# A change to a kernel

A Trainium2 kernel in Tile. Each change is traced through the code before it is run; then its result is given, and at the end why.

## The inputs

From the reference program:

~~~python
kernel_name = 'mk_conv_attn_hybrid_d2_conv_nchw256_68f6f3'
~~~

The reference program's inputs, by name, type and shape:

~~~text
x: float32 [2, 256, 64, 64]
L0_conv_W_in: float32 [256, 512]
L0_conv_conv_w: float32 [256, 4]
L0_conv_conv_b: float32 [256]
L0_conv_W_x: float32 [256, 48]
L0_conv_W_dt: float32 [16, 256]
L0_conv_b_dt: float32 [256]
L0_conv_A_log: float32 [256, 16]
L0_conv_D: float32 [256]
L0_conv_W_out: float32 [256, 256]
L1_attn_ln_gamma: float32 [256]
L1_attn_ln_beta: float32 [256]
L1_attn_f_in_proj_w: float32 [1024, 256]
L1_attn_f_conv_w: float32 [512, 1, 4]
L1_attn_f_conv_b: float32 [512]
L1_attn_f_x_proj_w: float32 [48, 512]
L1_attn_f_dt_proj_w: float32 [512, 16]
L1_attn_f_dt_proj_b: float32 [512]
L1_attn_f_A_log: float32 [512, 16]
L1_attn_f_D: float32 [512]
L1_attn_f_out_proj_w: float32 [256, 512]
L1_attn_b_in_proj_w: float32 [1024, 256]
L1_attn_b_conv_w: float32 [512, 1, 4]
L1_attn_b_conv_b: float32 [512]
L1_attn_b_x_proj_w: float32 [48, 512]
L1_attn_b_dt_proj_w: float32 [512, 16]
L1_attn_b_dt_proj_b: float32 [512]
L1_attn_b_A_log: float32 [512, 16]
L1_attn_b_D: float32 [512]
L1_attn_b_out_proj_w: float32 [256, 512]
L1_ffn_Wr: float32 [256, 8]
L1_ffn_br: float32 [8]
L1_ffn_W1: float32 [8, 256, 256]
L1_ffn_b1: float32 [8, 256]
L1_ffn_g1: float32 [8, 256]
L1_ffn_be1: float32 [8, 256]
L1_ffn_m1: float32 [8, 256]
L1_ffn_v1: float32 [8, 256]
L1_ffn_W2: float32 [8, 256, 256]
L1_ffn_b2: float32 [8, 256]
L1_ffn_g2: float32 [8, 256]
L1_ffn_be2: float32 [8, 256]
L1_ffn_m2: float32 [8, 256]
L1_ffn_v2: float32 [8, 256]
L1_ffn_Wo: float32 [8, 256, 256]
L1_ffn_bo: float32 [8, 256]
~~~

## The kernel

This version passes the check below. Parts that the changes do not touch are left out, as marked.

~~~python
from contextlib import ExitStack
import concourse.bass as bass
import concourse.tile as tile
from concourse import mybir
from concourse.masks import make_identity
from concourse._compat import with_exitstack
F32 = mybir.dt.float32
AF = mybir.ActivationFunctionType
ALU = mybir.AluOpType
AX = mybir.AxisListType
P = 128
NB, C, L = 2, 256, 4096
KC = C // P
T = 512
NCH = L // T
NS = 16
DTR = 16
# ... lines 18 to 39 stand in the diff
        self.at.setdefault((slot, queue), []).append(fn)
# ... lines 41 to 49 stand in the diff
    nc = tc.nc
    PSUM = bass.MemoryType.PSUM
    DRAM = bass.MemoryType.DRAM
    const = ctx.enter_context(tc.tile_pool(name="const", bufs=1))
    drp = ctx.enter_context(tc.tile_pool(name="drp", bufs=1, space=DRAM))
    ident = const.tile([P, P], F32, name="ident")
    make_identity(nc, ident)
    mean_w = const.tile([P, P], F32, name="mean_w")
    nc.vector.memset(mean_w, 1.0 / C)
    one_col = const.tile([P, 1], F32, name="one_col")
    nc.vector.memset(one_col, 1.0)
    eps5 = const.tile([P, 1], F32, name="eps5")
# ... lines 62 to 77 left out
    t_dram = [drp.tile([P, KC, L], F32, name=f"t_dram{b}") for b in range(NB)]
    n2_dram = [drp.tile([P, NCH, KC, T], F32, name=f"n2_dram{b}") for b in range(NB)]
    def rsqrt(dst, src, eps, scale=1.0):
        nc.scalar.activation(dst, src, AF.Ln, bias=eps, scale=scale)
        nc.scalar.activation(dst, dst, AF.Exp, scale=-0.5)
    def centred(pool, psp, x, tag):
        n = x.shape[2]
        ps = psp.tile([P, T], F32, tag="ps", name=f"mean_{tag}")
        for k in range(KC):
            nc.tensor.matmul(ps[:, :n], mean_w, x[:, k, :], start=(k == 0), stop=(k == KC - 1))
        cen = pool.tile([P, KC, T], F32, tag="cen", name=f"cen_{tag}")
# ... lines 89 to 92 left out
        nc.scalar.activation(sq, cen, AF.Square)
        var = psp.tile([P, T], F32, tag="ps", name=f"var_{tag}")
        for k in range(KC):
            nc.tensor.matmul(var, mean_w, sq[:, k, :], start=(k == 0), stop=(k == KC - 1))
        return cen, sq, var
    def over_channels(t):
        return t.rearrange("p (o t) -> p o t", o=1).to_broadcast([P, KC, T])
    with ExitStack() as st:
        wp = st.enter_context(tc.tile_pool(name="wp", bufs=1))
        wk = st.enter_context(tc.tile_pool(name="wk", bufs=1))
# ... lines 103 to 111 stand in the diff
        nc.sync.dma_start(one_row, a["one_row"])
        stack = const.tile([P, CG], F32, name="stack")
# ... lines 114 to 121 stand in the diff
        nc.vector.tensor_scalar(
            blk8, g16.rearrange("p (g o) -> p g o", o=1).to_broadcast([P, P // 8, 8]),
# ... lines 124 to 163 stand in the diff
            nc.vector.memset(job.xs[:, :, 0:3], 0.0)
        def stats_of(b):
            st6 = wp.tile([P, KC, NCH, nc.vector.BN_STATS_DIM], F32, tag="st6", name=f"st6_{b}")
            return st6
        def group_norm(st6, jobs_of, tag):
            mv = wk.tile([P, KC, 2], F32, tag="mv", name=f"mv_{tag}")
            for k in range(KC):
                nc.vector.bn_aggr(mv[:, k, :], st6[:, k, :, :].rearrange("p c s -> p (c s)"))
            mean, var = mv[:, :, 0], mv[:, :, 1]
            ps = psp.tile([P, T], F32, tag="ps", name=f"gm_{tag}")
            nc.tensor.matmul(ps[:, :KC], blk8, mean, start=True, stop=True)
            dm = wk.tile([P, KC], F32, tag="dm", name=f"dm_{tag}")
            nc.vector.tensor_tensor(dm, mean, ps[:, :KC], ALU.subtract)
            nc.vector.tensor_tensor(dm, dm, dm, ALU.mult)
            nc.vector.tensor_tensor(dm, dm, var, ALU.add)
            nc.tensor.matmul(ps[:, KC : 2 * KC], blk8, dm, start=True, stop=True)
            gs = wp.tile([P, KC], F32, tag="gn_s", name=f"gn_s_{tag}", bufs=2)
            rsqrt(gs, ps[:, KC : 2 * KC], eps5)
            gb = wp.tile([P, KC], F32, tag="gn_b", name=f"gn_b_{tag}", bufs=2)
            nc.vector.scalar_tensor_tensor(gb, ps[:, :KC], -1.0, gs, ALU.mult, ALU.mult)
            jobs_of.gs, jobs_of.gb = gs, gb
        l0 = dict(W_in=a["l0_W_in"], W_x=a["l0_W_x"], W_dt=a["l0_W_dt"], W_out=a["l0_W_out"], vec=a["l0_vec"])
# ... lines 186 to 198 stand in the diff
                ck["nx"] = wk.tile([P, KC, T], F32, tag="nx", name=f"nx_{tag}", bufs=2)
            if job.flip:
# ... lines 201 to 222 stand in the diff
                for k in range(KC):
                    nc.tensor.matmul(
                        ck["ps"], mean_w, ck["x"][:, k, :], start=(k == 0), stop=(k == KC - 1)
                    )
            def centre():
# ... lines 228 to 250 stand in the diff
                        ck["nx"][:, k, :], ck["cen"][:, k, :], AF.Identity,
                        bias=lngb[:, 1, k : k + 1], scale=lngb[:, 0, k : k + 1],
                    )
            def store():
# ... lines 255 to 263 stand in the diff
            ps = psp.tile([P, T], F32, tag="ps", name=name)
            for k in range(KC):
                rhs = ck["nx"][:, k, ::-1] if job.flip else ck["nx"][:, k, :]
                nc.tensor.matmul(
                    ps, job.w["in"][:, k, m * P : (m + 1) * P], rhs,
# ... lines 269 to 277 stand in the diff
                    ps[0] = in_proj(job, ck, j, f"xs_{tag}_{j}")
                def act():
# ... lines 280 to 315 stand in the diff
                    nc.scalar.activation(ck["dbc"], v["ps"], AF.Identity, bias=one_row)
                    ck["bc"] = bcd.tile([2, NS, T], F32, tag="bc", name=f"bcd_{tag}")
# ... lines 318 to 350 stand in the diff
                    v["ps"] = in_proj(job, ck, nj + j, f"z_{tag}_{j}")
# ... lines 352 to 393 stand in the diff
        nq = len(quads)
        bq, da, y = {}, {}, {}
        pending, wanted = [], []
        def at(g):
            i, jp, n = quads[g]
            return i, 2 * jp + n // SG, n % SG
        def load_states(i, h, sg):
            t = bcp.tile([P, T], F32, tag=f"bc{h}", name=f"bc{h}_{tags[i]}_{sg}", bufs=5)
            src = cks[i]["bc"][h, sg * SG : (sg + 1) * SG, :]
            nc.sync.dma_start(
                t, src.rearrange("s (o t) -> s o t", o=1).to_broadcast([SG, CG, T])
            )
            cks[i]["bc", h, sg] = t
        def load_rep(i, key, j):
            t = wk.tile([P, SG, T], F32, tag=f"r{key}", name=f"r{key}_{tags[i]}_{j}", bufs=2)
            src = cks[i]["rep", key, j].rearrange("(q c) t -> c q t", q=SG)
# ... lines 410 to 424 stand in the diff
            for p in list(pending):
                if p[0] <= slot and (p[1] if len(p[1]) > 1 else p[1][0]) in cks[p[3]]:
                    pending.remove(p)
                    p[2]()
        def want_b(*gs):
            wanted.extend(g for g in gs if g < nq)
            while wanted:
                i, j, sg = at(wanted[0])
                if ("bc", 0, sg) not in cks[i] or ("rxdt", j) not in cks[i]:
                    break
                emit_b(wanted.pop(0))
        def over_groups(t):
            return t.rearrange("p (o t) -> p o t", o=1).to_broadcast([P, SG, T])
        def emit_b(g):
            i, j, sg = at(g)
            ck = cks[i]
            bq[g] = bqp.tile([P, SG, T], F32, tag="bq", name=f"bq_{g}")
            nc.gpsimd.tensor_tensor(bq[g], ck["rxdt", j], over_groups(ck["bc", 0, sg]), ALU.mult)
        def emit_decay(g, h):
            if g >= nq or ("rdt", at(g)[1]) not in cks[at(g)[0]]:
                return
            i, j, sg = at(g)
            da[g, h] = ps_d.tile([P, 2, T], F32, tag="da", name=f"da_{g}_{h}")
            for k in range(2):
                q = 2 * h + k
                nc.scalar.activation(
                    da[g, h][:, k, :], cks[i]["rdt", j][:, q, :], AF.Exp,
                    scale=steps[i][0].w["a"][:, j, q * SG + sg : q * SG + sg + 1],
                )
        def emit_scan(g, h, k):
            i, j, sg = at(g)
            job, c = steps[i]
            d, q = da[g, h], 2 * h + k
            b = bq[g][:, q, :]
            nc.vector.tensor_tensor_scan(
                b if quads[g][2] in POOL_C else d[:, k, :], d[:, k, :], b,
                job.h[:, j, sg, q : q + 1] if c else 0.0, ALU.mult, ALU.add,
# ... lines 462 to 476 stand in the diff
        def emit_sum(g):
            i, j, sg = at(g)
            for q in range(SG):
                nc.tensor.matmul(
                    y[i, j][q * CG : (q + 1) * CG, :], stack, bq[g][:, q, :],
                    start=False, stop=(sg == SG - 1),
                )
        def emit_skip(i, j):
            y[i, j] = ps_y.tile([P, T], F32, tag="y", name=f"y_{i}_{j}")
            nc.tensor.matmul(
                y[i, j], steps[i][0].w["d"][:, j, :], cks[i]["xc", j], start=True, stop=False
            )
# ... lines 489 to 495 stand in the diff
            def load():
# ... lines 497 to 518 stand in the diff
            nc.sync.dma_start(
                t, a["x"][0].rearrange("(k p) (q l) -> p q k l", p=P, q=4)[:, q].rearrange("p k (h t) -> p k h t", h=2)
            )
            for k in range(KC):
# ... lines 523 to 631 stand in the diff
        ps_o = st.enter_context(tc.tile_pool(name="ps_o", bufs=1, space=PSUM))
        psp = st.enter_context(tc.tile_pool(name="psm", bufs=4, space=PSUM))
        wr = mw.tile([P, KC, E], F32, name="wr")
        nc.sync.dma_start(wr, a["Wr"].rearrange("(k p) e -> p k e", p=P))
# ... lines 636 to 639 left out
        bo = mw.tile([E, C], F32, name="bo")
# ... lines 641 to 656 left out
        of = mw.tile([P, 2, E, KC], F32, name="of")
# ... lines 658 to 662 left out
        def tokens(i):
            s = slice(i * T, (i + 1) * T)
            xs, ns = [], []
            for b in range(NB):
                x = mk.tile([P, KC, T], F32, tag="x", name=f"x_{i}{b}", bufs=4)
                nc.sync.dma_start(x, t_dram[b][:, :, s])
                cen, _, var = centred(mk, psp, x, f"m{i}{b}")
# ... lines 670 to 678 left out
            ps = psp.tile([P, q, E], F32, tag="ps", name=f"lg_{i}")
# ... lines 680 to 701 left out
            pt = psp.tile([P, T], F32, tag="ps", name=f"wt_{i}")
# ... lines 703 to 710 left out
                ps = psp.tile([P, T], F32, tag="ps", name=f"hp{l}_{tag}_{m}")
# ... lines 712 to 721 left out
        def prepare(i):
            xs, ns = tokens(i)
            return xs, ns, route(i, ns)
        ready = prepare(0)
        for i in range(NCH):
            xs, ns, wt = ready
# ... lines 728 to 733 left out
            for e in range(E):
                wps = psp.tile([P, T], F32, tag="ps", name=f"wb_{i}_{e}")
# ... lines 736 to 748 left out
                if e == E // 2 and i + 1 < NCH:
                    ready = prepare(i + 1)
            for b in range(NB):
                o = mk.tile([P, KC, T], F32, tag="o", name=f"o_{i}{b}")
                nc.vector.tensor_tensor(o, y[:, b], xs[b], ALU.add)
# ... lines 754 to 756 left out
def kernel(**inputs):
    import numpy as np
    import concourse.bacc as bacc
    from concourse.bass_utils import run_bass_kernel_spmd
    g = {k: np.asarray(v) for k, v in inputs.items()}
# ... lines 762 to 778 stand in the diff
        return o
    arrays = {"x": g["x"].reshape(NB, C, L)}
# ... lines 781 to 797 stand in the diff
    )
    ffn = {k[7:]: v for k, v in g.items() if k.startswith("L1_ffn_")}
    for k in ("Wr", "W1", "W2", "Wo", "bo"):
        arrays[k] = ffn[k]
    arrays["br"] = ffn["br"].reshape(1, E)
    bn = np.stack([np.stack([ffn[f"{n}{l}"] for n in ("b", "g", "be", "m", "v")]) for l in (1, 2)])
    arrays["bn"] = bn.reshape(2, 5, E, KC, P).transpose(4, 0, 1, 2, 3)
    arrays = {f"in_{k}": np.ascontiguousarray(v) for k, v in arrays.items()}
    nc = bacc.Bacc("TRN2", target_bir_lowering=False, num_devices=1)
    aps = {
        k[3:]: nc.dram_tensor(k, v.shape, mybir.dt.from_np(v.dtype), kind="ExternalInput").ap()
# ... lines 809 to 815 left out
~~~

## The check

Each version is built for the chip and then run in the instruction-level simulator with its race detector on. The run must end, and the outputs must be finite and agree with the reference within bounds. A version can fail by a data race, a semaphore race, a deadlock, NaN or inf, wrong values, a read of memory that it has not written, or a refusal by the build. The simulator fills memory that was never written with NaN and refuses most reads of bytes that still belong to an earlier tile. Tile gives a tile its slot at its first write; tiles of one tag take their slots in the order in which the code first writes them, while other ready work may be reordered; a deadlock over slots is found when the kernel is built. The race detector takes semaphore waits and drains, with what follows from them, as order. Queue order serves between TensorE's matmuls and transposes, except in the row-tile case below; on another engine it does not order a compute instruction's write after an earlier compute instruction's read, whatever the distance. It also counts as data races, when nothing orders them, two engines on one PSUM bank and 32-partition quadrant, reads included; two matmuls from different row tiles of one tiling mode into one bank and quadrant; and two Pool instructions in which different Q7 cores both read or both write the same 16 partitions, the cores being counted from each operand's start partition. A wait on an engine's compute instruction covers its earlier compute instructions. Most reads of SBUF or PSUM bytes last written under another tensor's name are refused, padding included.

## Change 1, to the kernel above

~~~diff
--- before.py
+++ after.py
@@ -18,22 +18,33 @@
 QN = 8
 SG = 4
 CG = P // SG
-POOL_C = {0: 2, 2: 4, 3: 5, 5: 7}
+POOL_C = (0, 2, 3, 5)
+SUMS = {
+    (0, 0): (-1,), (2, 0): (0, 1), (4, 0): (2,), (5, 0): (3,), (6, 1): (4,), (7, 0): (5, 6),
+}
 POOL_AT = {0: "b3", 1: "c0 b4 b5", 3: "c2 b6", 4: "c3 b7", 6: "c5 b8 b9", 7: "b10"}
-POOL_AT_2 = {**POOL_AT, 6: "c5 b8", 7: "b9 b10"}
+TILES = [(r, col, (col - r) % 2) for r, col in ((0, 0), (1, 1), (0, 1), (1, 0))]
+SLOTS = {
+    2: dict(xs=(-23, -22), conv=(-20,), dbc=-16, dt=(-14, -13), z=(-10, -9), out=(4, 5)),
+    4: dict(
+        xs=(-25, -24, -20, -19), conv=(-22, -17), dbc=-13, dt=(-11, -9, -7, -5), z=(-3, -2, 5, 6),
+        out=(3, 4),
+    ),
+}
+FIRST = -60
 E = 8
 V_CW, V_CB, V_DB, V_D, V_A = 0, 4, 5, 6, 7
 NV = V_A + NS
 M_B, M_G, M_BE, M_M, M_V = range(5)
 class Scan:
-    def __init__(self, params, w, din, batch, layer, flip):
+    def __init__(self, params, din, batch, layer, flip):
         self.params, self.din, self.nj = params, din, din // P
         self.batch, self.layer, self.flip = batch, layer, flip
-        self.w = w
     def cols(self, c):
         c = NCH - 1 - c if self.flip else c
         return slice(c * T, (c + 1) * T)
 class Slots:
+    QUEUES = ("sp", "pe", "act", "dve", "pool")
     def __init__(self):
         self.at = {}
     def put(self, slot, queue, fn):
@@ -41,9 +52,9 @@
     def run(self, slot, queue):
         for fn in self.at.pop((slot, queue), []):
             fn()
-    def drain(self, upto):
-        for slot in range(upto):
-            for queue in ("sp", "pe", "act", "dve", "pool"):
+    def run_all(self, first, end):
+        for slot in range(first, end):
+            for queue in self.QUEUES:
                 self.run(slot, queue)
 @with_exitstack
 def hybrid_kernel(ctx: ExitStack, tc: tile.TileContext, a: dict, out: bass.AP):
@@ -103,9 +114,9 @@
         bcp = st.enter_context(tc.tile_pool(name="bcp", bufs=4))
         bcd = st.enter_context(tc.tile_pool(name="bcd", bufs=2, space=DRAM))
         bqp = st.enter_context(tc.tile_pool(name="bqp", bufs=6))
-        ps_y = st.enter_context(tc.tile_pool(name="ps_y", bufs=2, space=PSUM))
+        ps_y = st.enter_context(tc.tile_pool(name="ps_y", bufs=1, space=PSUM))
         ps_d = st.enter_context(tc.tile_pool(name="ps_d", bufs=2, space=PSUM))
-        psp = st.enter_context(tc.tile_pool(name="psp", bufs=2, space=PSUM))
+        psp = st.enter_context(tc.tile_pool(name="psp", bufs=3, space=PSUM))
         lngb = const.tile([P, 2, KC], F32, name="lngb")
         nc.sync.dma_start(lngb, a["ln_gb"])
         one_row = const.tile([P, 1], F32, name="one_row")
@@ -114,8 +125,9 @@
         nc.vector.tensor_reduce(
             stack, ident.rearrange("p (s c) -> p c s", s=SG), AX.X, ALU.add
         )
-        half = const.tile([P, P], F32, name="half")
-        nc.vector.tensor_scalar(half, ident, 0.5, None, ALU.mult)
+        half = const.tile([P, P // 2], F32, name="half")
+        nc.vector.tensor_reduce(half, ident.rearrange("p (s c) -> p c s", s=2), AX.X, ALU.add)
+        nc.vector.tensor_scalar(half, half, 0.5, None, ALU.mult)
         blk8 = const.tile([P, P // 8, 8], F32, name="blk8")
         g16 = const.tile([P, P // 8], F32, name="g16")
         nc.vector.tensor_reduce(g16, ident.rearrange("p (g k) -> p g k", k=8), AX.X, ALU.add)
@@ -124,40 +136,44 @@
             1.0 / 8, None, ALU.mult,
         )
         blk8 = blk8.rearrange("p g k -> p (g k)")
-        def load_weights(job, tag, sl, last_skip):
-            nj, w = job.nj, job.w
+        sl = Slots()
+        def load_weights(job, tag, s0):
+            nj, w = job.nj, {}
+            job.w = w
             def load():
-                vec = wp.tile([P, nj, NV], F32, tag="vec", name=f"vec_{tag}", bufs=2)
-                nc.sync.dma_start(vec, job.params["vec"])
-                w["vec"] = vec
-                w["in"] = wp.tile([P, KC, 2 * job.din], F32, tag="w_in", name=f"w_in_{tag}")
-                nc.sync.dma_start(w["in"], job.params["W_in"].rearrange("(k p) n -> p k n", p=P))
+                w["vec"] = wp.tile([P, nj, NV], F32, tag="vec", name=f"vec_{tag}", bufs=2)
+                nc.sync.dma_start(w["vec"], job.params["vec"])
                 w["x"] = wp.tile([P, nj, P], F32, tag="w_x", name=f"w_x_{tag}")
                 nc.sync.dma_start(w["x"], job.params["W_x"].rearrange("(j p) n -> p j n", p=P))
                 w["dt"] = wp.tile([P, job.din], F32, tag="w_dt", name=f"w_dt_{tag}")
                 nc.sync.dma_start(w["dt"], job.params["W_dt"])
+            def load_in():
+                w["in"] = wp.tile([P, KC, 2 * job.din], F32, tag="w_in", name=f"w_in_{tag}")
+                nc.sync.dma_start(w["in"], job.params["W_in"].rearrange("(k p) n -> p k n", p=P))
+            def load_out():
+                w["out"] = wp.tile([P, nj, C], F32, tag="w_out", name=f"w_out_{tag}")
+                nc.sync.dma_start(w["out"], job.params["W_out"].rearrange("(j p) n -> p j n", p=P))
             def small():
                 w["cb"] = wp.tile([P, nj], F32, tag="w_cb", name=f"w_cb_{tag}", bufs=2)
                 nc.scalar.mul(w["cb"], w["vec"][:, :, V_CB], 0.5)
                 w["a"] = wp.tile([P, nj, NS], F32, tag="w_a", name=f"w_a_{tag}", bufs=2)
                 nc.scalar.activation(w["a"], w["vec"][:, :, V_A:], AF.Exp)
                 nc.scalar.mul(w["a"], w["a"], -1.0)
-                w["conv"] = wp.tile([P, nj, 4, P], F32, tag="w_conv", name=f"w_conv_{tag}")
-            def diagonals(j):
-                for k in range(4):
-                    nc.scalar.mul(w["conv"][:, j, k, :], half, w["vec"][:, j, V_CW + k : V_CW + k + 1])
+                w["conv"] = wp.tile([P, nj, 4, P // 2], F32, tag="w_conv", name=f"w_conv_{tag}")
+                for j in range(nj):
+                    for k in range(4):
+                        nc.scalar.mul(
+                            w["conv"][:, j, k, :], half, w["vec"][:, j, V_CW + k : V_CW + k + 1]
+                        )
             def skips():
                 w["d"] = wp.tile([P, nj, P], F32, tag="w_d", name=f"w_d_{tag}")
                 for j in range(nj):
                     nc.scalar.mul(w["d"][:, j, :], ident, w["vec"][:, j, V_D : V_D + 1])
-            sl.put(0, "sp", load)
-            sl.put(1, "act", small)
-            for j in range(nj):
-                sl.put(1 + j, "act", lambda j=j: diagonals(j))
-            sl.put(last_skip + 1, "act", skips)
-        def load_out(job, tag):
-            w = job.w["out"] = wp.tile([P, job.nj, C], F32, tag="w_out", name=f"w_out_{tag}")
-            nc.sync.dma_start(w, job.params["W_out"].rearrange("(j p) n -> p j n", p=P))
+            sl.put(s0 - 28, "sp", load)
+            sl.put(s0 - 26, "sp", load_in)
+            sl.put(s0 - 25, "act", small)
+            sl.put(s0 - 2, "act", skips)
+            sl.put(s0 + 6, "sp", load_out)
         def start_job(job, tag):
             job.h = wp.tile([P, job.nj, SG, SG], F32, tag="h_state", name=f"h_state_{tag}", bufs=2)
             job.xs = wk.tile([P, job.nj, T + 3], F32, tag="xs", name=f"xs_{tag}")
@@ -186,13 +202,14 @@
         lf, lb = (
             {k: a[f"{d}_{k}"] for k in ("W_in", "W_x", "W_dt", "W_out", "vec")} for d in "fb"
         )
-        kinds = [(l0, {}, 256, 0, False), (lf, {}, 512, 1, False), (lb, {}, 512, 1, True)]
-        jobs = [Scan(p, w, d, b, layer, flip) for p, w, d, layer, flip in kinds for b in range(NB)]
+        kinds = [(l0, 256, 0, False), (lf, 512, 1, False), (lb, 512, 1, True)]
+        jobs = [Scan(p, d, b, layer, flip) for b in range(NB) for p, d, layer, flip in kinds]
         steps = [(job, c) for job in jobs for c in range(NCH)]
+        starts = [sum(8 * job.nj for job, _ in steps[:i]) for i in range(len(steps) + 1)]
         cks = [{} for _ in steps]
         tags = [f"{n}_{c}" for n in range(len(jobs)) for c in range(NCH)]
-        def norm(i, s0, sl):
-            (job, c), ck, tag = steps[i], cks[i], tags[i]
+        def norm(i):
+            (job, c), ck, tag, s0 = steps[i], cks[i], tags[i], starts[i]
             s = job.cols(c)
             b = job.batch
             def alloc():
@@ -201,22 +218,22 @@
                 def load():
                     alloc()
                     nc.sync.dma_start(ck["nx"], n2_dram[b][:, NCH - 1 - c, :, :])
-                sl.put(s0, "sp", load)
+                sl.put(s0 - 29, "sp", load)
                 return
             def load_x():
-                alloc()
                 ck["x"] = wk.tile([P, KC, T], F32, tag="x", name=f"x_{tag}")
                 src = t_dram[b] if job.layer else a["x"][b].rearrange("(k p) l -> p k l", p=P)
                 nc.sync.dma_start(ck["x"], src[:, :, s])
-            sl.put(max(s0 - 4, 0), "sp", load_x)
             if job.layer == 0:
                 def scale():
+                    alloc()
                     for k in range(KC):
                         nc.scalar.activation(
                             ck["nx"][:, k, :], ck["x"][:, k, :], AF.Identity,
                             bias=job.gb[:, k : k + 1], scale=job.gs[:, k : k + 1],
                         )
-                sl.put(s0, "act", scale)
+                sl.put(s0 - 29, "sp", load_x)
+                sl.put(s0 - 25, "act", scale)
                 return
             def mean():
                 ck["ps"] = psp.tile([P, T], F32, tag="ps", name=f"mean_{tag}")
@@ -228,23 +245,23 @@
                 ck["cen"] = wk.tile([P, KC, T], F32, tag="cen", name=f"cen_{tag}")
                 nc.vector.tensor_tensor(ck["cen"], ck["x"], over_channels(ck["ps"]), ALU.subtract)
             def square():
-                ck["n1"] = wk.tile([P, KC, T], F32, tag="n1", name=f"n1_{tag}")
-                nc.scalar.activation(ck["n1"], ck["cen"], AF.Square)
+                alloc()
+                nc.scalar.activation(ck["nx"], ck["cen"], AF.Square)
             def variance():
                 ck["var"] = psp.tile([P, T], F32, tag="ps", name=f"var_{tag}")
                 for k in range(KC):
                     nc.tensor.matmul(
-                        ck["var"], mean_w, ck["n1"][:, k, :], start=(k == 0), stop=(k == KC - 1)
+                        ck["var"], mean_w, ck["nx"][:, k, :], start=(k == 0), stop=(k == KC - 1)
                     )
             def roots():
                 ck["r1"] = psp.tile([P, T], F32, tag="ps", name=f"r1_{tag}")
                 rsqrt(ck["r1"], ck["var"], eps5)
                 rsqrt(ck["var"], ck["var"], eps10, scale=1.0 + 1e-5)
             def divide():
-                nc.vector.tensor_tensor(ck["n1"], ck["cen"], over_channels(ck["r1"]), ALU.mult)
+                nc.vector.tensor_tensor(ck["nx"], ck["cen"], over_channels(ck["r1"]), ALU.mult)
                 nc.vector.tensor_tensor(ck["cen"], ck["cen"], over_channels(ck["var"]), ALU.mult)
             def add():
-                nc.gpsimd.tensor_tensor(ck["x"], ck["x"], ck["n1"], ALU.add)
+                nc.gpsimd.tensor_tensor(ck["x"], ck["x"], ck["nx"], ALU.add)
             def affine():
                 for k in range(KC):
                     nc.scalar.activation(
@@ -255,9 +272,9 @@
                 nc.sync.dma_start(n2_dram[b][:, c, :, :], ck["nx"])
                 nc.sync.dma_start(t_dram[b][:, :, s], ck["x"])
             for d, queue, fn in (
-                (0, "pe", mean), (1, "dve", centre), (2, "act", square), (3, "pe", variance),
-                (4, "act", roots), (5, "dve", divide), (6, "pool", add), (6, "act", affine),
-                (7, "sp", store),
+                (-46, "sp", load_x), (-42, "pe", mean), (-41, "dve", centre), (-40, "act", square),
+                (-39, "pe", variance), (-38, "act", roots), (-37, "dve", divide), (-37, "pool", add),
+                (-35, "act", affine), (-34, "sp", store),
             ):
                 sl.put(s0 + d, queue, fn)
         def in_proj(job, ck, m, name):
@@ -269,9 +286,9 @@
                     start=(k == 0), stop=(k == KC - 1),
                 )
             return ps
-        def prepare(i, s0, sl, rate=1):
-            (job, c), ck, tag = steps[i], cks[i], tags[i]
-            nj, w = job.nj, job.w
+        def prepare(i):
+            (job, c), ck, tag, s0 = steps[i], cks[i], tags[i], starts[i]
+            nj, at = job.nj, SLOTS[job.nj]
             def xs(j):
                 ps = {}
                 def pe():
@@ -280,36 +297,43 @@
                     if j == 0 and c:
                         nc.scalar.copy(job.xs[:, :, 0:3], job.xs[:, :, T : T + 3])
                     nc.scalar.copy(job.xs[:, j, 3:], ps[0])
-                return pe, act, None
-            def conv(j):
-                v = {}
+                return (0, "pe", pe), (1, "act", act)
+            def conv(jp):
+                v, th = {}, {}
                 def pe():
-                    v["ps"] = psp.tile([P, T], F32, tag="ps", name=f"conv_{tag}_{j}")
+                    for r in range(2):
+                        v[r] = psp.tile([P, T], F32, tag="ps", name=f"conv_{tag}_{jp}{r}")
                     for k in range(4):
-                        nc.tensor.matmul(
-                            v["ps"], w["conv"][:, j, k, :], job.xs[:, j, k : k + T],
-                            start=(k == 0), stop=(k == 3),
-                        )
-                def act():
-                    if j == 0:
+                        for r, col, j in TILES:
+                            rows = slice(64 * r, 64 * r + 64)
+                            nc.tensor.matmul(
+                                v[r][64 * col : 64 * col + 64, :], job.w["conv"][rows, 2 * jp + j, k, :],
+                                job.xs[rows, 2 * jp + j, k : k + T], start=(k == 0), stop=(k == 3),
+                            )
+                def act(r):
+                    if jp == 0 and r == 0:
                         nc.scalar.preload_act_table_set("exp_and_others")
-                    v["th"] = wk.tile([P, T], F32, tag="th", name=f"thx_{tag}_{j}", bufs=3)
-                    nc.scalar.activation(v["th"], v["ps"], AF.Tanh, bias=w["cb"][:, j : j + 1])
-                    nc.scalar.activation(v["th"], v["th"], AF.Identity, bias=one_col)
-                def dve():
+                    j = 2 * jp + r
+                    th[r] = wk.tile([P, T], F32, tag="th", name=f"thx_{tag}_{j}", bufs=4)
+                    nc.scalar.activation(th[r], v[r], AF.Tanh, bias=job.w["cb"][:, j : j + 1])
+                    nc.scalar.activation(th[r], th[r], AF.Identity, bias=one_col)
+                def dve(r):
+                    j = 2 * jp + r
                     ck["xc", j] = wk.tile([P, T], F32, tag="xc", name=f"xc_{tag}_{j}", bufs=6)
                     nc.vector.scalar_tensor_tensor(
-                        ck["xc", j], v["ps"], w["cb"][:, j : j + 1], v["th"], ALU.add, ALU.mult
-                    )
-                return pe, act, dve
+                        ck["xc", j], v[r], job.w["cb"][:, j : j + 1], th[r], ALU.add, ALU.mult
+                    )
+                return (
+                    (0, "pe", pe), (1, "act", lambda: act(0)), (2, "act", lambda: act(1)),
+                    (2, "dve", lambda: dve(0)), (3, "dve", lambda: dve(1)),
+                )
             def x_proj():
                 v = {}
                 def pe():
                     v["ps"] = psp.tile([P, T], F32, tag="ps", name=f"dbc_{tag}")
                     for j in range(nj):
                         nc.tensor.matmul(
-                            v["ps"], w["x"][:, j, :], ck["xc", j],
-                            start=(j == 0), stop=(j == nj - 1),
+                            v["ps"], job.w["x"][:, j, :], ck["xc", j], start=(j == 0), stop=(j == nj - 1)
                         )
                 def act():
                     ck["dbc"] = wk.tile([P, T], F32, tag="dbc", name=f"dbc_{tag}")
@@ -318,33 +342,35 @@
                     nc.sync.dma_start(
                         ck["bc"].rearrange("h s t -> (h s) t"), ck["dbc"][DTR + 1 : DTR + 1 + 2 * NS, :]
                     )
-                return pe, act, None
+                return (0, "pe", pe), (1, "act", act)
             def softplus(j):
                 v = {}
                 def pe():
                     v["ps"] = psp.tile([P, T], F32, tag="ps", name=f"dt_{tag}_{j}")
                     nc.tensor.matmul(
-                        v["ps"], w["dt"][:, j * P : (j + 1) * P], ck["dbc"], start=True, stop=True
+                        v["ps"], job.w["dt"][:, j * P : (j + 1) * P], ck["dbc"], start=True, stop=True
                     )
                 def act():
                     if j == 0:
                         nc.scalar.preload_act_table_set("natural_log_exp_and_others")
-                    v["th"] = wk.tile([P, T], F32, tag="th", name=f"sp_{tag}_{j}", bufs=3)
-                    nc.scalar.activation(v["th"], v["ps"], AF.Abs)
-                    nc.scalar.activation(v["th"], v["th"], AF.Exp, scale=-1.0)
-                    nc.scalar.activation(v["th"], v["th"], AF.Ln, bias=one_col)
+                    v["dt"] = wk.tile([P, T], F32, tag="th", name=f"sp_{tag}_{j}", bufs=4)
+                    nc.scalar.activation(v["dt"], v["ps"], AF.Abs)
+                    nc.scalar.activation(v["dt"], v["dt"], AF.Exp, scale=-1.0)
+                    nc.scalar.activation(v["dt"], v["dt"], AF.Ln, bias=one_col)
                 def dve():
-                    v["dt"] = wk.tile([P, T], F32, tag="dt", name=f"dt_{tag}_{j}", bufs=2)
-                    nc.vector.scalar_tensor_tensor(v["dt"], v["ps"], 0.0, v["th"], ALU.max, ALU.add)
+                    nc.vector.scalar_tensor_tensor(v["dt"], v["ps"], 0.0, v["dt"], ALU.max, ALU.add)
                 def pool():
-                    v["xdt"] = wk.tile([P, T], F32, tag="xdt", name=f"xdt_{tag}_{j}", bufs=2)
+                    v["xdt"] = wk.tile([P, T], F32, tag="xdt", name=f"xdt_{tag}_{j}", bufs=4)
                     nc.gpsimd.tensor_tensor(v["xdt"], v["dt"], ck["xc", j], ALU.mult)
                 def store(key):
                     d = ck["rep", key, j] = bcd.tile(
                         [P, T], F32, tag=f"{key}{j}", name=f"{key}d_{tag}_{j}"
                     )
                     nc.sync.dma_start(d, v[key])
-                return pe, act, dve, pool, lambda: store("dt"), lambda: store("xdt")
+                return (
+                    (0, "pe", pe), (1, "act", act), (2, "dve", dve), (2, "pool", pool),
+                    (3, "sp", lambda: store("dt")), (3, "sp", lambda: store("xdt")),
+                )
             def gate(j):
                 v = {}
                 def pe():
@@ -352,42 +378,29 @@
                 def act():
                     if j == 0:
                         nc.scalar.preload_act_table_set("exp_and_others")
-                    v["th"] = wk.tile([P, T], F32, tag="th", name=f"thz_{tag}_{j}", bufs=3)
+                    v["th"] = wk.tile([P, T], F32, tag="th", name=f"thz_{tag}_{j}", bufs=4)
                     nc.scalar.activation(v["th"], v["ps"], AF.Tanh, scale=0.5)
                 def dve():
-                    ck["sz", j] = wk.tile([P, T], F32, tag="sz", name=f"sz_{tag}_{j}", bufs=8)
+                    ck["sz", j] = wk.tile([P, T], F32, tag="sz", name=f"sz_{tag}_{j}", bufs=6)
                     nc.vector.scalar_tensor_tensor(
                         ck["sz", j], v["th"], 1.0, v["ps"], ALU.add, ALU.mult
                     )
-                return pe, act, dve
-            def put(s, fns):
-                queues = ((0, "pe"), (1, "act"), (2, "dve"), (2, "pool"), (3, "sp"), (4, "sp"))
-                for (d, queue), fn in zip(queues, fns):
-                    if fn is not None:
-                        sl.put(s + d, queue, fn)
+                return (0, "pe", pe), (1, "act", act), (2, "dve", dve)
+            def put(slot, work):
+                for d, queue, fn in work:
+                    sl.put(s0 + slot + d, queue, fn)
             if c == 0:
-                if "in" not in w:
-                    load_weights(job, tag, sl, 8 * steps[i - 1][0].nj - 7 if i else 4)
-                    s0 = max(s0, 4)
-                sl.put(s0, "act", lambda: start_job(job, tag))
-            if nj == 2 or rate == 2:
-                order = [f(j) for f in (xs, conv) for j in range(nj)]
-            else:
-                order = [xs(0), xs(1), conv(0), xs(2), conv(1), xs(3), conv(2), conv(3)]
-            for n, fns in enumerate(order):
-                put(s0 + n // rate, fns)
-            s0 += len(order) // rate
-            put(s0 + 2, x_proj())
-            s0 += 4
+                load_weights(job, tag, s0)
+                sl.put(s0 + at["xs"][0], "act", lambda: start_job(job, tag))
             for j in range(nj):
-                put(s0 + j // rate, softplus(j))
-            s0 += nj // rate
-            if i + 1 < len(steps):
-                norm(i + 1, s0, sl)
-                s0 += 6 if steps[i + 1][0].layer and not steps[i + 1][0].flip else 1
+                put(at["xs"][j], xs(j))
+                put(at["dt"][j], softplus(j))
+            for jp in range(nj // 2):
+                put(at["conv"][jp], conv(jp))
+            put(at["dbc"], x_proj())
+            early = nj == 2 and c == NCH - 1
             for j in range(nj):
-                put(s0 + j, gate(j))
-            return s0 + nj + 2
+                put(at["z"][j] - (2 if early else 0), gate(j))
         quads = [
             (i, jp, n) for i, (job, _) in enumerate(steps) for jp in range(job.nj // 2) for n in range(QN)
         ]
@@ -410,15 +423,14 @@
             for s in range(SG):
                 nc.sync.dma_start(t[s * CG : (s + 1) * CG], src)
             cks[i]["r" + key, j] = t
-        def load_later(i, slot):
-            nj = steps[i][0].nj
+        def load_later(i):
             for sg, (b, c) in enumerate(((-16, -16), (-13, -6), (-12, -1), (-9, 0))):
-                pending.append((slot + b, ("bc",), lambda sg=sg: load_states(i, 0, sg), i))
-                pending.append((slot + c, ("bc",), lambda sg=sg: load_states(i, 1, sg), i))
-            for j in range(nj):
+                pending.append((starts[i] + b, ("bc",), lambda sg=sg: load_states(i, 0, sg), i))
+                pending.append((starts[i] + c, ("bc",), lambda sg=sg: load_states(i, 1, sg), i))
+            for j in range(steps[i][0].nj):
                 for key, off in (("xdt", (-10, -12)[j % 2]), ("dt", -4)):
                     pending.append(
-                        (slot + 8 * j + off, ("rep", key, j), lambda j=j, key=key: load_rep(i, key, j), i)
+                        (starts[i] + 8 * j + off, ("rep", key, j), lambda j=j, key=key: load_rep(i, key, j), i)
                     )
             pending.sort(key=lambda p: p[0])
         def flush(slot):
@@ -462,15 +474,19 @@
             )
         def emit_times_c(g, h):
             i, j, sg = at(g)
-            d, two = da.pop((g, h)), slice(2 * h, 2 * h + 2)
+            d, two = da[g, h], slice(2 * h, 2 * h + 2)
             nc.vector.tensor_tensor(
                 bq[g][:, two, :], d,
                 cks[i]["bc", 1, sg].rearrange("p (o t) -> p o t", o=1).to_broadcast([P, 2, T]), ALU.mult,
             )
-            nc.vector.tensor_copy(steps[i][0].h[:, j, sg, two], d[:, :, T - 1])
-        def emit_carry(g):
+        def emit_carry(g, h):
             i, j, sg = at(g)
-            nc.scalar.copy(steps[i][0].h[:, j, sg, :], bq[g][:, :, T - 1])
+            if quads[g][2] not in POOL_C:
+                nc.scalar.copy(
+                    steps[i][0].h[:, j, sg, 2 * h : 2 * h + 2], da.pop((g, h))[:, :, T - 1]
+                )
+            elif h:
+                nc.scalar.copy(steps[i][0].h[:, j, sg, :], bq[g][:, :, T - 1])
         def emit_times_c_quad(g):
             i, j, sg = at(g)
             nc.gpsimd.tensor_tensor(bq[g], bq[g], over_groups(cks[i]["bc", 1, sg]), ALU.mult)
@@ -489,7 +505,7 @@
         def emit_gate(i, j):
             sz = cks[i]["sz", j]
             nc.vector.scalar_tensor_tensor(sz, y.pop((i, j)), 0.5, sz, ALU.mult, ALU.mult)
-        def finish(i, s0, sl):
+        def finish(i):
             (job, c), ck, tag = steps[i], cks[i], tags[i]
             s, b = job.cols(c), job.batch
             v = {}
@@ -497,22 +513,22 @@
                 v["x"] = wk.tile([P, KC, T], F32, tag="xr", name=f"xr_{tag}")
                 src = t_dram[b] if job.layer else a["x"][b].rearrange("(k p) l -> p k l", p=P)
                 nc.sync.dma_start(v["x"], src[:, :, s])
+            def over_time(m):
+                return v["x"][:, m, ::-1] if job.flip else v["x"][:, m, :]
             def project(m):
                 v[m] = psp.tile([P, T], F32, tag="ps", name=f"o_{tag}_{m}")
+                nc.tensor.matmul(v[m], ident, over_time(m), start=True, stop=False)
                 for j in range(job.nj):
                     nc.tensor.matmul(
                         v[m], job.w["out"][:, j, m * P : (m + 1) * P], ck["sz", j],
-                        start=(j == 0), stop=(j == job.nj - 1),
-                    )
-            def add(m):
-                x = v["x"][:, m, :]
-                x = x[:, ::-1] if job.flip else x
-                nc.vector.tensor_tensor(x, v[m], x, ALU.add)
-            sl.put(max(s0 - 3, 0), "sp", load)
-            for m in range(KC):
-                sl.put(s0 + m, "pe", lambda m=m: project(m))
-                sl.put(s0 + m + 2, "dve", lambda m=m: add(m))
-            sl.put(s0 + KC + 2, "sp", lambda: nc.sync.dma_start(t_dram[b][:, :, s], v["x"]))
+                        start=False, stop=(j == job.nj - 1),
+                    )
+            s0 = starts[i + 1]
+            sl.put(s0 - 3, "sp", load)
+            for m, slot in enumerate(SLOTS[job.nj]["out"]):
+                sl.put(s0 + slot, "pe", lambda m=m: project(m))
+                sl.put(s0 + slot + 1, "act", lambda m=m: nc.scalar.copy(over_time(m), v[m]))
+            sl.put(s0 + slot + 2, "sp", lambda: nc.sync.dma_start(t_dram[b][:, :, s], v["x"]))
         st6 = stats_of(0)
         for q in range(4):
             t = bqp.tile([P, KC, 2, T], F32, tag="bq", name=f"gx_{q}")
@@ -523,109 +539,70 @@
                 for h in range(2):
                     nc.vector.bn_stats(st6[:, k, 2 * q + h, :], t[:, k, h, :])
         group_norm(st6, jobs[0], "0")
-        sl = Slots()
-        norm(0, 4, sl)
-        sl.drain(20)
-        sl = Slots()
-        end = prepare(0, 0, sl)
-        sl.drain(end + 8)
-        load_later(0, 0)
+        for i in range(len(steps)):
+            norm(i)
+            prepare(i)
+            load_later(i)
+            finish(i)
+        st6 = stats_of(1)
+        def chunk_stats(n, s0):
+            v = {}
+            def load():
+                v["x"] = wk.tile([P, KC, T], F32, tag="cen", name=f"xst_{n}")
+                nc.sync.dma_start(
+                    v["x"], a["x"][1].rearrange("(k p) l -> p k l", p=P)[:, :, n * T : (n + 1) * T]
+                )
+            def stat():
+                for k in range(KC):
+                    nc.vector.bn_stats(st6[:, k, n, :], v["x"][:, k, :])
+            sl.put(s0, "sp", load)
+            sl.put(s0 + 4, "dve", stat)
+        for n in range(NCH):
+            chunk_stats(n, starts[2 * NCH + n // 2] + 16 * (n % 2))
+        sl.put(starts[2 * NCH + 5], "dve", lambda: group_norm(st6, jobs[len(jobs) // NB], "1"))
+        sl.run_all(FIRST, 0)
         flush(0)
         want_b(0, 1, 2)
         emit_decay(0, 0)
         in_order()
         done = []
-        st6 = None
-        for i, (job, c) in enumerate(steps):
-            sl = Slots()
-            np_ = job.nj // 2
-            wide = job.nj == 4
-            if job.w.get("out_of") is not job.params:
-                job.w["out_of"] = job.params
-                sl.put(8, "sp", lambda job=job, tag=tags[i]: load_out(job, tag))
-            if i:
-                finish(i - 1, 3 if wide else 5, sl)
-            if i + 1 < len(steps):
-                prepare(i + 1, 4 if wide else 0, sl, 1 if wide or steps[i + 1][0].nj == 2 else 2)
-            if i < 4:
-                def chunk_stats(k, c=c):
-                    v = {}
-                    def load():
-                        v["x"] = wk.tile([P, KC, T], F32, tag="cen", name=f"xst_{c}_{k}")
-                        nc.sync.dma_start(
-                            v["x"],
-                            a["x"][1].rearrange("(k p) l -> p k l", p=P)[:, :, (2 * c + k) * T : (2 * c + k + 1) * T],
-                        )
-                    def stat():
-                        for kk in range(KC):
-                            nc.vector.bn_stats(st6[:, kk, 2 * c + k, :], v["x"][:, kk, :])
-                    return load, stat
-                if i == 0:
-                    st6 = stats_of(1)
-                for k in range(2):
-                    load, stat = chunk_stats(k)
-                    sl.put(4 + 6 * k, "sp", load)
-                    sl.put(7 + 6 * k, "dve", stat)
-            if i == 5:
-                sl.put(15, "dve", lambda: group_norm(st6, jobs[1], "1"))
-            g0 = quads.index((i, 0, 0))
-            if i + 1 < len(steps):
-                load_later(i + 1, 2 * g0 + 2 * QN * np_)
-            for q in range(np_ * QN):
-                g = g0 + q
-                _, jp, n = quads[g]
-                for h in range(2):
-                    slot = 2 * q + h
-                    first = slot % (2 * QN)
-                    sl.run(slot, "sp")
-                    flush(2 * g0 + slot)
-                    if first in (2, 12) and done:
-                        emit_gate(*done.pop(0))
-                    if first in (1, 9):
-                        emit_skip(i, 2 * jp + first // 8)
-                    sl.run(slot, "pe")
-                    if h == 0:
-                        if g and (n - 1) % QN not in POOL_C:
-                            emit_sum(g - 1)
-                        for m, due in POOL_C.items():
-                            if due == n:
-                                emit_sum(g - n + m)
-                        if n in (0, 5) and g:
-                            done.append(at(g - 1 - n % 4)[:2])
-                    if h == 0 and n - 1 in POOL_C:
-                        emit_carry(g - 1)
-                    if h == 0:
-                        emit_decay(g, 1)
-                    else:
-                        emit_decay(g + 1, 0)
-                    sl.run(slot, "act")
-                    emit_scan(g, h, 0)
-                    sl.run(slot, "dve")
-                    emit_scan(g, h, 1)
-                    if n not in POOL_C:
-                        emit_times_c(g, h)
-                    if h == 0:
-                        for what in (POOL_AT if wide else POOL_AT_2).get(n, "").split():
-                            m = g - n + int(what[1:])
-                            if what[0] == "c":
-                                emit_times_c_quad(m)
-                            else:
-                                want_b(m)
-                    sl.run(slot, "pool")
+        for g in range(nq):
+            i, jp, n = quads[g]
+            for h in range(2):
+                slot = 2 * g + h
+                sl.run(slot, "sp")
+                flush(slot)
+                if (n, h) in ((1, 0), (6, 0)) and done:
+                    emit_gate(*done.pop(0))
+                if (n, h) in ((1, 1), (6, 1)):
+                    emit_skip(i, 2 * jp + n // SG)
+                sl.run(slot, "pe")
+                for m in SUMS.get((n, h), ()):
+                    if g - n + m >= 0:
+                        emit_sum(g - n + m)
+                if (n, h) in ((0, 0), (5, 0)) and g:
+                    done.append(at(g - 1 - n % 4)[:2])
+                if slot:
+                    emit_carry(*divmod(slot - 1, 2))
+                emit_decay(*divmod(slot + 1, 2))
+                sl.run(slot, "act")
+                emit_scan(g, h, 0)
+                sl.run(slot, "dve")
+                emit_scan(g, h, 1)
+                if n not in POOL_C:
+                    emit_times_c(g, h)
+                if h == 0:
+                    for what in POOL_AT.get(n, "").split():
+                        m = g - n + int(what[1:])
+                        if what[0] == "c":
+                            emit_times_c_quad(m)
+                        else:
+                            want_b(m)
+                sl.run(slot, "pool")
             in_order()
-            if sl.at or wanted:
-                sl.drain(64)
-                flush(2 * g + 2)
-                want_b()
-                if (g + 1, 0) not in da:
-                    emit_decay(g + 1, 0)
-        g = nq - 1
         emit_sum(g)
-        i = len(steps) - 1
         emit_gate(i, steps[i][0].nj - 1)
-        sl = Slots()
-        finish(i, 0, sl)
-        sl.drain(10)
+        sl.run_all(2 * nq, 2 * nq + 10)
     with ExitStack() as st:
         mw = st.enter_context(tc.tile_pool(name="mw", bufs=1))
         mk = st.enter_context(tc.tile_pool(name="mk", bufs=2))
@@ -762,17 +739,31 @@
     def parts(v):
         v = v.reshape(-1, P, *v.shape[1:])
         return np.ascontiguousarray(np.swapaxes(v, 0, 1))
+    def tiled(din):
+        o = np.empty(din, np.int64)
+        for jp in range(din // (2 * P)):
+            for r, col, j in TILES:
+                at, of = (2 * jp + r) * P + 64 * col, (2 * jp + j) * P + 64 * r
+                o[at : at + 64] = np.arange(of, of + 64)
+        return o
+    def z_last(w):
+        din = w.shape[1] // 2
+        return np.concatenate([w[:, :din], w[:, din:][:, tiled(din)]], axis=1)
     def vec(conv_w, conv_b, dt_b, D, A_log):
+        o = tiled(len(D))
+        conv_b, dt_b, D, A_log = conv_b[o], dt_b[o], D[o], A_log[o]
         cols = [conv_w.reshape(-1, 4), conv_b[:, None], dt_b[:, None], D[:, None]]
         nj = A_log.shape[0] // P
         decay = A_log.reshape(nj, SG, CG, NS // SG, SG).transpose(4, 2, 0, 1, 3).reshape(P, nj, NS)
         return np.concatenate([parts(np.concatenate(cols, axis=1)), decay], axis=2)
     def x_cols(w):
+        w = w[tiled(w.shape[0])]
         o = np.zeros((w.shape[0], P), w.dtype)
         o[:, :DTR] = w[:, :DTR]
         o[:, DTR + 1 : DTR + 1 + 2 * NS] = w[:, DTR:]
         return o
     def dt_rows(w, b):
+        w, b = w[:, tiled(w.shape[1])], b[tiled(w.shape[1])]
         o = np.zeros((P, w.shape[1]), w.dtype)
         o[:DTR] = w
         o[DTR] = b
@@ -781,17 +772,17 @@
     arrays["one_row"] = np.zeros((P, 1), np.float32)
     arrays["one_row"][DTR] = 1.0
     l0 = {k[8:]: v for k, v in g.items() if k.startswith("L0_conv_")}
-    arrays["l0_W_in"] = l0["W_in"]
-    arrays["l0_W_out"] = l0["W_out"]
+    arrays["l0_W_in"] = z_last(l0["W_in"])
+    arrays["l0_W_out"] = l0["W_out"][tiled(l0["W_out"].shape[0])]
     arrays["l0_W_x"] = x_cols(l0["W_x"])
     arrays["l0_W_dt"] = dt_rows(l0["W_dt"], l0["b_dt"])
     arrays["l0_vec"] = vec(l0["conv_w"], l0["conv_b"], l0["b_dt"], l0["D"], l0["A_log"])
     for d in "fb":
         l1 = {k[10:]: v for k, v in g.items() if k.startswith(f"L1_attn_{d}_")}
-        arrays[f"{d}_W_in"] = l1["in_proj_w"].T
+        arrays[f"{d}_W_in"] = z_last(l1["in_proj_w"].T)
         arrays[f"{d}_W_x"] = x_cols(l1["x_proj_w"].T)
         arrays[f"{d}_W_dt"] = dt_rows(l1["dt_proj_w"].T, l1["dt_proj_b"])
-        arrays[f"{d}_W_out"] = l1["out_proj_w"].T
+        arrays[f"{d}_W_out"] = l1["out_proj_w"].T[tiled(l1["out_proj_w"].shape[1])]
         arrays[f"{d}_vec"] = vec(l1["conv_w"], l1["conv_b"], l1["dt_proj_b"], l1["D"], l1["A_log"])
     arrays["ln_gb"] = np.stack(
         [parts(g["L1_attn_ln_gamma"]), parts(g["L1_attn_ln_beta"])], axis=1
~~~

### Trace

1. Hunks in order.
 - Constants: `POOL_C` becomes a tuple; `SUMS`, `TILES`, `SLOTS` and `FIRST` are new.
 - `Scan` loses `w`; `Slots.drain` becomes `run_all`.
 - PSUM: `ps_y` goes 2 to 1 and `psp` goes 2 to 3.
 - `half` becomes [128, 64]. `load_weights` takes absolute slots and makes a dict per job.
 - Job order becomes l0, lf, lb per batch. `starts` gives absolute slots.
 - `norm`: tag `n1` is gone, `nx` holds the squares, and loads and stages sit at offsets from `starts[i]`.
 - `prepare`: conv in 64x64 tiles, `th` with 4 bufs, `xdt` with 4, `sz` with 6, tag `dt` gone.
 - Carry moves to ACT. `finish` adds the residual through an `ident` matmul.
 - The main loop is flat over `g`.
 - The host permutes channels with `tiled`.

2. PSUM room. `ps_y` takes 1 bank, `ps_d` takes 2 tiles of 2 banks, and `psp` takes 3. The sum is 8 of 8 banks, so it fits.

3. Do conv's row tiles share a bank? The output is `v[r][64 * col : 64 * col + 64, :]`, with rows `64 * r`. Row tile 0 writes only `v[0]` and row tile 1 only `v[1]`. The Trainium skill on PSUM says a start flag clears bits per bank and written quadrants, so the two column halves, two quadrants each, stay independent over k = 0..3. Separate banks per `r` close this.

4. Is the channel permutation consistent? `TILES` is (0,0,0), (1,1,0), (0,1,1), (1,0,1). Tile 2jp+r, half col, receives channel (2jp+j)*128 + 64r + c. `tiled` sets `o[at : at + 64]` from exactly that `of`. Conv bias, dt bias, D, A_log, rows of W_x and W_out, columns of W_dt and the z columns are permuted. `conv_w` and the xs columns are not, which matches xs keeping its old order. The values agree.

5. Sums and y. Sums fall as follows: 0,1 at (2,0); 2 at (4,0); 3 at (5,0); 4 at (6,1); 5,6 at (7,0); 7 at the next (0,0). Skips are at (1,1) and (6,1), one half-slot after the gates at (1,0) and (6,0). One y bank therefore suffices: each gate reads before the next skip writes.

6. Weights with one slot. For nj=2 the last z matmuls run at s0-28 and s0-27, before `load_in` at s0-26. For nj=4 the last z is at s0-32+6 = s0-26 on pe, and `load_in` at s0-26 on sp is traced just before it. The load waits for that matmul, which needs nothing from the load. No cycle. `w_d`: last skip at s0-3, rewritten at s0-2. `w_out`: last project at s0+5, reloaded at s0+6.

7. Tags with exact counts. `xc`, nj=4: allocations at s+12, 13, 17, 18 of the next step. At s+18 live tiles are j2, j3 and four new, 6 of 6. `sz`, nj=4: four old until s+36 plus two at s+31, 32, 6 of 6. Both hold.

8. `nx`, 2 bufs, in code order around the change from l0 to lf. `starts[7]` = 112 and `starts[8]` = 128. Step 7 (l0, c=7) allocates in `scale` at 112-25 = 87 on act. Step 8 (lf, c=0) allocates in `square` at 128-40 = 88. Step 6's tile has its last z read at 96-9 = 87, earlier in that slot. The count fits, with step 7's first write ahead of step 8's.

9. `x` has one slot: `ck["x"] = wk.tile([P, KC, T], F32, tag="x", name=f"x_{tag}")` in a pool with bufs=1. Within l0: load at s0-29, scale at s0-25, period 16, no overlap. Within lf: load at s0-46, store at s0-34, period 32, no overlap. At the change, step 8 loads at 128-46 = 82, while step 7 loads at 112-29 = 83. So step 8's x is first written before step 7's.

10. Can x of step 7 get the slot? It needs release of x of step 8, whose accessors are `mean` (86), `centre` (87), `add` (91) and `store` (94). `add` reads `ck["nx"]` of step 8, first written by `square` at 88.

11. Could step 8's chain run ahead of step 7 by reordering? Its `square` is the first write of a `nx` tile, and tiles of one tag are first written in code order. So it must follow step 7's `scale` at 87, which reads `ck["x"]` of step 7. The circle: load x7 waits for release of x8; that needs add of step 8; that needs nx8; nx8 comes after nx7; nx7 needs x7. A second tie is SP, where `store` of step 8 (94) is written behind load x7 (83). No scheduling freedom opens the circle, and the same overlap recurs for batch 1 at `starts[32]`.

12. Remaining places. `cen` for `chunk_stats` runs from `starts[16]`, after lf's last norm at `starts[15]-37`. `group_norm` at `starts[21]` precedes the scale at `starts[24]-25`. SBUF shrinks: n1, dt, sz and w_conv give back more than th and xdt take. Lines such as `in_order`'s body are left out and are not needed here.

13. Weighing. Banks, row tiles and permutation hold. The single `x` slot crossed with `nx` order is a closed cycle on every schedule, met when the build allocates slots, before any value is computed. The forecast is a deadlock.

Verdict before the run: it deadlocks (chance of passing: 4 in 100).

### Result

The version deadlocked.

~~~text
DeadlockException: Deadlock detected!
Tile x_0_7_1881 (needed by I-1882, InstDMACopy from kernel.py::226) is waiting for a slot of tag 'x' of pool 'wk' (bufs=1); all of that tag's slots are held by x_1_0_1860.
If the tiles on a line above must be live at the same time, raise bufs= for their tag or give some of them another tag.
  line 803, in kernel: with tile.TileContext(nc) as tc:
~~~

## Trying a fix

Steps 9 to 11 found this fault: `x_1_0_1860` is step 8's tile, holding the one slot of tag `x` in pool `wk` (bufs=1), and `x_0_7_1881`, loaded by I-1882, is step 7's. A second slot opens that circle at both batches.

~~~diff
--- before.py
+++ after.py
@@ -222,5 +222,5 @@
                 return
             def load_x():
-                ck["x"] = wk.tile([P, KC, T], F32, tag="x", name=f"x_{tag}")
+                ck["x"] = wk.tile([P, KC, T], F32, tag="x", name=f"x_{tag}", bufs=2)
                 src = t_dram[b] if job.layer else a["x"][b].rearrange("(k p) l -> p k l", p=P)
                 nc.sync.dma_start(ck["x"], src[:, :, s])
~~~

Step 6 frees its x at slot 71, so steps 8 and 7 can hold one slot each from 82 and 83; the same spacing holds at `starts[32]`. The slot costs 4 KiB per partition. The change frees 16 KiB through n1, dt, sz and w_conv and spends 6 KiB on th and xdt, so space should do. The main risk is a second fault that the early deadlock hid, in the single y bank, the three `ps` banks or the exactly filled `xc` and `sz`; recounts of these hold. Chance of passing: 83 in 100.

The patched version passed the check.

The pass confirms that two slots for tag `x` end the deadlock and that no fault stood behind it in this check; the patched version was not run on a chip. The patch cures the fault for the check. It gives up 4 KiB of SBUF per partition and no overlap of the change. It does not show the circle at `starts[32]` by itself, since the failing build stopped at the first. No other place needs mending.

## Why change 1 failed

The deciding rules are the single slot, which a tile keeps until its last accessor has finished, and the order of first writes within one tag. The second ties `square` of step 8 to `scale` of step 7; that edge is read from the code, as the message names only the `x` tiles.

The kernel before the change queued one norm in each pass of its main loop, through `prepare`, and drained what the pass had left, so no two `x` tiles crossed there.

On a chip. The build stops while the instructions are being ordered, so no program exists and nothing reaches a chip.

The trace in hindsight. The forecast was right, and by the right cause. Steps 8 to 11 decided it, and the slots that they give recount.

Step 12 is false in one place: "lf's last norm at `starts[15]-37`". `affine` still reads `ck["cen"]` at `starts[15] - 35`. The conclusion stands, since `starts[16]` lies 32 slots after `starts[15]`. The second tie of step 11, on SP, is not needed for the circle.

The bank sum of 8, the tiled conv, the permutation and the counts for `xc` and `sz` were left as sound. The patched version keeps all of those lines, so its pass supports them in the simulator.

To carry over. When work of different step kinds is moved to absolute slots with different lead offsets, compare the first and last use of each tag's tiles across the boundary between kinds, count the tiles that must be live together against that tag's slots, and follow the code order of every other tag those stages write first.
